# A change to a kernel

A Trainium2 kernel in raw Bass. Each change is traced through the code before it is run; then its result is given, and at the end why.

## The inputs

From the reference program:

~~~python
kernel_name = 'mk_flamingo_gated_d2_seqx_r8_7bd7d8'
~~~

The reference program's inputs, by name, type and shape:

~~~text
x: float32 [4, 256, 256]
ctx_2048: float32 [4, 256, 256]
g_xattn: float32 [2]
g_ffn: float32 [2]
L0_ffn_gate_w: float32 [256, 8]
L0_ffn_w1: float32 [8, 256, 128]
L0_ffn_b1: float32 [8, 128]
L0_ffn_w2: float32 [8, 128, 256]
L0_ffn_b2: float32 [8, 256]
L0_ffn_shared_w1: float32 [256, 256]
L0_ffn_shared_b1: float32 [256]
L0_ffn_shared_w2: float32 [256, 256]
L0_ffn_shared_b2: float32 [256]
L1_ffn_rw1: float32 [256, 128]
L1_ffn_rw2: float32 [128, 8]
L1_ffn_w1: float32 [8, 256, 1024]
L1_ffn_b1: float32 [8, 1024]
L1_ffn_w2: float32 [8, 1024, 256]
L1_ffn_b2: float32 [8, 256]
~~~

## The kernel

This version passes the check below. Parts that the changes do not touch are left out, as marked.

~~~python
from contextlib import ExitStack
import numpy as np
import concourse.bass as bass
from concourse import mybir
F32 = mybir.dt.float32
BF16 = mybir.dt.bfloat16
F16 = mybir.dt.float16
I32 = mybir.dt.int32
U32 = mybir.dt.uint32
ALU = mybir.AluOpType
ACT = mybir.ActivationFunctionType
AX = mybir.AxisListType
P = 128
# ... lines 14 to 17 left out
X_SCALE = 256.0
W_SCALE = 64.0
G_SCALE = 16.0
# ... lines 21 to 25 left out
    def __init__(self, sem, step=1):
        self.sem, self.step, self.n = sem, step, 0
# ... lines 28 to 31 left out
def flamingo(nc, x, ctx, ctx_t, gates2, gate_w, w1a, b1a, w2a, b2a, rw1, rw2, w1d, b1d, w2d, b2d, out):
    N, D = x.shape
    T = N // P
    KC = D // P
    E = gate_w.shape[2]
    B = 4
    S = N // B
    HT = T // 2
    CA = w1a.shape[1]
    with ExitStack() as stack:
        def sb(name, shape, dt):
            return stack.enter_context(nc.sbuf_tensor(name, shape, dt))
        def sem(name):
            return stack.enter_context(nc.semaphore(name))
        HEADS = 16
        DH = D // HEADS
        ROWS = len(Q_PART) * DH
        HID = w1d.shape[3]
        HC8 = HID // P
        PAIRS = 2 * N
        TILES = PAIRS // P + E - 1
# ... lines 53 to 55 left out
        ROW = D + E
        token_rows = nc.dram_tensor("token_rows", [N, ROW], U32).ap()
        k_parts = nc.dram_tensor("k_parts", [3, D, N], BF16).ap()
        W1_ = sb("W1", [P, 64 * 256], F32)
        arena = sb("arena", [P, 113 * 256], F32)
        def at(kb, shape, dt):
            size = 1
            for n in shape:
                size *= n
            words = size * mybir.dt.size(dt) // 4
            o = int(kb * 256)
            v = arena[:, o:o + words].bitcast(dt) if dt != F32 else arena[:, o:o + words]
            if len(shape) == 1:
                return v
            names = "abcd"[:len(shape)]
            return v.rearrange(f"p ({' '.join(names)}) -> p {' '.join(names)}",
                               **{c: n for c, n in zip(names, shape)})
        X = sb("X", [P, T, D], F32)
# ... lines 74 to 78 left out
        tg = sb("tg", [P, 4], F32)
# ... lines 80 to 86 left out
        KS = W1_[:, 48 * 256:60 * 256].bitcast(BF16).rearrange("p (s k n) -> p s k n", s=3, k=KC)
        KR = W1_[:, 40 * 256:48 * 256].rearrange("p (k n) -> p k n", k=KC)
# ... lines 89 to 100 left out
        after = sb("after", [P, P], F32)
        ones = sb("ones", [P, P], F32)
# ... lines 103 to 111 left out
        WM = sb("WM", [P, 2, 2, HEADS], F32)
# ... lines 113 to 118 left out
        STG = sb("STG", [P, 2, HID], F32)
# ... lines 120 to 123 left out
        RHL = at(92, [2, N], F16)
        GROUPS, LANE = 4, 32
        GB16 = at(96, [HC8, E, LANE], F16)
# ... lines 127 to 129 left out
        XR = at(106, [2, ROW], U32)
        W1S = [at(72, [2, KC, HID], F16), at(80, [2, KC, HID], F16),
               STG[:, :, :].rearrange("p i n -> p (i n)").bitcast(F16)
               .rearrange("p (s k n) -> p s k n", s=2, k=KC)]
        XRH = XR.rearrange("p q w -> p (q w)").bitcast(F16).rearrange("p (q w) -> p q w", q=2)[:, :, 0:2 * D]
        XRG = XR.rearrange("p q w -> p (q w)").bitcast(F32).rearrange("p (q w) -> p q w", q=2)[:, :, D:ROW]
        XT = at(108.25, [2, KC, 2, P], F16)
# ... lines 137 to 155 stand in the diff
        WS = sb("WS", [P, 2], F32)
        GD = at(64, [2, HID], F32)
        GDL = at(88, [2, 2, HID], F16)
        RW1R = at(97.5, [KC, P], F32)
        RW1 = at(111, [2, KC, P], F16)
        RW2R = sb("RW2R", [P, E], F32)
        RW2 = sb("RW2", [P, 2, E], F16)
        B1D = sb("B1D", [P, E, HC8], F32)
        GB = sb("GB", [P, E, HC8], F32)
        GBH = sb("GBH", [P, E, HC8], F16)
# ... lines 166 to 197 stand in the diff
        XR1 = W1_[:, 4 * 256:8 * 256].rearrange("p (t d) -> p t d", t=HT)
        XQ = W1_[:, 8 * 256:10 * 256].bitcast(BF16).rearrange("p (t d) -> p t d", t=HT)
        XQT = W1_[:, 10 * 256:12 * 256].bitcast(BF16).rearrange("p (k n) -> p k n", k=KC)
        VC = W1_[:, 12 * 256:16 * 256].rearrange("p (k n) -> p k n", k=KC)
# ... lines 202 to 224 left out
        sxw = sb("sxw", [P, T, 2, KC], F32)
        logits = LG
# ... lines 227 to 234 stand in the diff
        gates = sb("gates", [P, T, E + 1], F32)
        gates_t = at(107, [N], F32)[0:E + 1]
# ... lines 237 to 239 left out
        bank = [stack.enter_context(nc.psum_tensor(f"bank{i}", [P, 512], F32)) for i in range(8)]
# ... lines 241 to 316 left out
        s_pv = sem("values_product")
# ... lines 318 to 324 left out
        s_dw_small = sem("d_small_weights_landed")
        s_stg = [sem(f"weights_landed{i}") for i in range(2)]
        s_wscaled = sem("weights_scaled")
        s_whi = sem("weights_high")
        s_wlo = sem("weights_low")
        s_wlate = sem("late_weights_low")
        s_dconst = sem("d_constants_made")
        s_rw = sem("router_weights_split")
# ... lines 333 to 341 left out
        s_dlg = sem("router_logits")
        s_dl = sem("router_logits_less_max")
# ... lines 344 to 349 stand in the diff
        s_inv = sem("slot_tokens_product")
        s_gi = sem("slot_rows_ready")
        s_dwe = sem("expert_weights_of_tokens")
        s_rows = sem("token_rows_stored")
        s_fold = sem("group_fold_made")
        s_cg = sem("idle_outputs_by_group")
# ... lines 356 to 360 left out
        s_gb16 = sem("gelu_of_b1_spread")
        s_ce = sem("idle_outputs_product")
        s_ce_sb = sem("idle_outputs_in_sbuf")
        s_coef = sem("coefficients_ready")
# ... lines 365 to 382 left out
        ROUTED = [sum(c < E for _, c in UNITS[:n + 1]) for n in range(2 * CA)]
        SPLIT_AFTER = {2 * CA - 9: 3, 2 * CA - 7: 4, 2 * CA - 5: 5, 2 * CA - 3: 6, 2 * CA - 2: 7, 2 * CA - 1: 8}
        DOWN_BANK = (7, 5, 6, 4, 5, 6, 4, 5)
        BLOCKS = 4 * E
        ORDER = ([("w1", e) for e in range(E - 1)] + [("w2", e) for e in range(E // 2, E)]
                 + [("w1", E - 1), ("w2", 0), ("w2", 1), ("w2", 3), ("w2", 2)])
        EARLY, MIDDLE, LATE = 2 * (E - 1), 2 * (E - 1) + E, 2 * (E - 1) + E + 4
# ... lines 390 to 395 stand in the diff
            if which == "w1":
                return w1d[:, e, half], W1[:, e, 0, half], W1[:, e, 1, half]
            cs = slice(half * HC8 // 2, (half + 1) * HC8 // 2)
            flat = lambda a: a.rearrange("p c d -> p (c d)")
            return flat(w2d[:, e, cs]), W2[:, e, cs, 0], W2[:, e, cs, 1]
        @block.sync
        def _(sp):
            def load_weights(i):
                if i >= 2:
                    sp.wait_ge(s_wlo, i - 1)
                sp.dma_start(STG[:, i % 2], weight_block(i)[0]).then_inc(s_stg[i % 2], 16)
            for h in range(2):
                sp.dma_start(X[:, h * HT:(h + 1) * HT, :],
                             x[h * HT * P:(h + 1) * HT * P, :].rearrange("(t p) d -> p t d", p=P)
                             ).then_inc(s_x[h], 16)
            sp.dma_start(WRAW, w1a.rearrange("p c k h -> p (c k h)")).then_inc(s_w1raw, 16)
            sp.dma_start(W2A, w2a).then_inc(s_w2raw, 16)
            sp.dma_start(B9[:, :], b2a).then_inc(s_w2raw, 16)
            sp.dma_start(CN, ctx.rearrange("(t p) d -> p t d", p=P)).then_inc(s_ctx, 16)
            for i in range(2):
                load_weights(i)
            sp.wait_ge(s_zero, 1)
            sp.dma_start(out[N:N + P, :], HV[:, 0]).then_inc(s_fill, 16)
            sp.wait_ge(s_kparts, 1)
# ... lines 420 to 422 left out
            sp.wait_ge(s_kparts_out, 16 * KC)
# ... lines 424 to 431 left out
            sp.wait_ge(s_up, 2 * CA)
# ... lines 433 to 435 left out
            def load_minus_max(b):
                sp.wait_ge(s_nms, b + 1)
                for s in range(1, 3):
                    sp.dma_start(QST[b % 2][ROWS + s:ROWS + s + 1], NMS[s * HEADS:(s + 1) * HEADS, :]
                                 ).then_inc(s_nmrow, 16)
            load_minus_max(0)
            for i in range(12, EARLY + 2):
                load_weights(i)
            load_minus_max(1)
            for i in range(EARLY + 2, EARLY + 4):
                load_weights(i)
            for b in range(2, B):
                sp.wait_ge(s_p2, 12 * (b - 1))
                load_k_stack(b)
                for i in range(EARLY + 2 * b, EARLY + 2 * b + 2):
                    load_weights(i)
# ... lines 452 to 468 stand in the diff
                e = sp.value_load(EID[0:1, bass.ds(j, 1)], min_val=0, max_val=E - 1)
                sp.dma_start(W1S[r].rearrange("p s k n -> p (s k n)"),
                             W1[:, e].rearrange("p s k n -> p (s k n)")).then_inc(s_w1s[r], 16)
            sp.wait_ge(s_eid, 1)
            sp.wait_ge(s_wlo, BLOCKS - 2)
            for r in range(2):
                load_tile_weights(r, r, first=True)
            sp.wait_ge(s_wlate, 2)
# ... lines 477 to 479 left out
            for h in range(2):
                sp.wait_ge(s_base_used, HT * (h + 1))
                sp.dma_start(out[h * HT * P:(h + 1) * HT * P, :].rearrange("(t p) d -> p t d", p=P),
                             X[:, h * HT:(h + 1) * HT, :]).then_inc(s_out, 16)
            with sp.Fori(0, LOOPS) as i:
                for r in range(UNROLL):
                    load_tile_weights(UNROLL * i + HEAD + 2 + r, (2 + r) % 3)
            sp.wait_ge(s_out, 32)
        @block.gpsimd
        def _(pool):
            nc.gpsimd.memset(ident[:, :], 0.0).then_inc(s_pool, 1)
            nc.gpsimd.memset(neg_half[:, :], -0.5).then_inc(s_const, 1)
            nc.gpsimd.iota(iota_e[:, :], [[1, E]], base=0, channel_multiplier=0,
                           allow_small_or_imprecise_dtypes=True).then_inc(s_const, 1)
            pool.wait_ge(s_pool, 1)
            nc.gpsimd.affine_select(out=ident[:, :], in_=ident[:, :], compare_op=ALU.not_equal,
                                    fill=1.0, base=0, pattern=[[-1, P]],
                                    channel_multiplier=1).then_inc(s_const, 1)
# ... lines 498 to 502 left out
            nc.gpsimd.memset(ones[:, :], 1.0).then_inc(s_pool, 1)
            nc.gpsimd.iota(hidden_n[:, :], [[-P, 2]], base=S - 1, channel_multiplier=-1,
                           allow_small_or_imprecise_dtypes=True).then_inc(s_masks, 1)
            nc.gpsimd.memset(floor[:, :], CAUSAL_FILL).then_inc(s_pool, 1)
            pool.wait_ge(s_pool, 4)
            nc.gpsimd.affine_select(out=neg_mask[:, :], in_=neg_mask[:, :], compare_op=ALU.is_ge, fill=NEVER,
                                    base=0, pattern=[[-1, P]], channel_multiplier=1).then_inc(s_masks, 1)
            nc.gpsimd.affine_select(out=after[:, :], in_=ones[:, :], compare_op=ALU.is_gt, fill=0.0,
                                    base=0, pattern=[[-1, P]], channel_multiplier=1).then_inc(s_masks, 1)
            nc.gpsimd.affine_select(out=floor[:, 1:2], in_=floor[:, 1:2], compare_op=ALU.not_equal, fill=-3e38,
                                    base=1 - P, pattern=[[0, 1]], channel_multiplier=1).then_inc(s_masks, 1)
# ... lines 514 to 540 left out
            for k, n in pieces:
                ins = nc.gpsimd.tensor_tensor(KS[:, 2, k, n], KR[:, k, n], KS[:, 1, k, n], ALU.subtract)
            ins.then_inc(s_kparts, 1)
            def weights_low(i):
                _, hi, lo = weight_block(i)
                pool.wait_ge(s_whi, i + 1)
                for c in range(HID // D):
                    src = STG[:, i % 2, c * D:(c + 1) * D]
                    h, l = ((a[:, c * D:(c + 1) * D] if len(hi.shape) == 2 else a[:, c]) for a in (hi, lo))
                    ins = nc.gpsimd.tensor_tensor(l, src, h, ALU.subtract)
                ins.then_inc(s_wlo, 1)
# ... lines 552 to 568 left out
            pool.wait_ge(s_wlo, 9)
# ... lines 570 to 572 left out
            for i in range(9, 11):
                weights_low(i)
            for g in range(2, 4):
                estimate_rstd(4 + g, g, 2)
            for b in range(B):
                if b:
                    hidden_share(b)
                if b == B - 1:
                    estimate_rstd(10, 2, 2)
                for i in C_BLOCKS[b]:
                    if b == B - 2 and i == C_BLOCKS[b][-1]:
                        for g in range(2):
                            estimate_rstd(8 + g, g, 2)
# ... lines 586 to 595 stand in the diff
            nc.gpsimd.iota(iota_p[:, :], [[1, P]], base=0, channel_multiplier=0,
                           allow_small_or_imprecise_dtypes=True).then_inc(s_dconst, 1)
            nc.gpsimd.iota(iota_slot[:, :], [[P, TILES]], base=0, channel_multiplier=0,
                           allow_small_or_imprecise_dtypes=True).then_inc(s_dconst, 1)
            nc.gpsimd.iota(token1[:, :], [[P, T]], base=1, channel_multiplier=1,
                           allow_small_or_imprecise_dtypes=True).then_inc(s_dconst, 1)
# ... lines 602 to 608 stand in the diff
                    pool.wait_ge(s_xt_ps, j - 1)
                    pool.wait_ge(s_ws, j - 1)
                pool.indirect_dma_start(XR[:, j % 2], None, token_rows[:, :],
                                        bass.IndirectOffsetOnAxis(ap=GI[:, j:j + 1], axis=0)
                                        ).then_inc(s_xr[j % 2], 16)
            def add_to_out(j):
# ... lines 615 to 617 left out
                else:
                    pool.wait_ge(s_gi, 2)
                    pool.wait_ge(s_out, 32)
                    pool.wait_ge(s_fill, 16)
                pool.indirect_dma_start(out[:, :], bass.IndirectOffsetOnAxis(ap=SI[:, j:j + 1], axis=0),
                                        YS[:, j % 2], None, compute_op=ALU.add).then_inc(s_sc, 16)
            pool.wait_ge(s_rows, 16 * 3)
            pool.wait_ge(s_gi, 1)
# ... lines 626 to 631 left out
            pool.wait_ge(s_sc, 16 * TILES)
        @block.scalar
        def _(act):
# ... lines 635 to 640 left out
            nc.scalar.activation(tg[:, :], g_raw[:, :], ACT.Tanh).then_inc(s_tg, 1)
            def scale_ctx(h):
# ... lines 643 to 646 left out
                for k in range(KC):
                    for i in range(HT):
                        ins = nc.scalar.activation(VC[:, k, i * P:(i + 1) * P],
                                                   CT[:, k, (h * HT + i) * P:(h * HT + i + 1) * P], ACT.Copy,
                                                   scale=rw[:, h, k, i:i + 1])
                ins.then_inc(s_vc, 1)
# ... lines 653 to 704 left out
            def weights_split(i):
                weights_scale(i)
                weights_high(i)
# ... lines 708 to 788 left out
            def hidden_weight(b):
# ... lines 790 to 792 left out
                nc.scalar.activation(WM[:, b % 2].rearrange("p i h -> p (i h)"),
                                     WZ[:, b % 2].rearrange("p i h -> p (i h)"), ACT.Exp,
                                     scale=0.25).then_inc(s_wm, 1)
            def exponentials(b, u):
                n = 12 * b + u
                act.wait_ge(s_p2, n + 1)
                if n >= 6:
                    act.wait_ge(s_pv, (n - 6) // 3 + 1)
                nc.scalar.activation(PT[:, n % 6], s2_bank[n % 2][:, :], ACT.Exp, scale=0.25).then_inc(s_pt, 1)
            def store_o(b, j):
                act.wait_ge(s_pv, 4 * b + 2 * j + 2)
# ... lines 804 to 825 left out
            for b in range(B):
                steps = [(f, i) for i in C_BLOCKS[b] for f in (weights_scale, weights_high)]
                for u in range(12):
                    if b + 1 < B and 1 <= u < 5:
                        store_q(b + 1, u - 1)
                    exponentials(b, u)
                    if b == B - 1 and u < HT:
                        row_high(u)
                    if b == B - 1 and u in (7, 10):
                        rows_t_out(u // 10)
                    if u == 8:
                        store_o(b, 0)
# ... lines 838 to 850 stand in the diff
                if t == HT + 2:
                    for i in D_BLOCKS[:2]:
                        weights_split(i)
                row_high(t)
                if t == HT:
                    for src, dst in ((RW1R.rearrange("p k h -> p (k h)"), RW1[:, 0].rearrange("p k h -> p (k h)")),
                                     (RW2R[:, :], RW2[:, 0])):
                        act.wait_ge(s_dw_small, 64)
                        nc.scalar.activation(dst, src, ACT.Copy, scale=W_SCALE).then_inc(s_rwh, 1)
            for j in range(2, 4):
                rows_t_out(j)
            for h in range(2):
# ... lines 863 to 874 stand in the diff
                act.wait_ge(s_xr[q], 16 * m + 16)
# ... lines 876 to 879 left out
                for hb in range(2):
                    for c in range(4 * hb, 4 * hb + 4):
# ... lines 882 to 884 left out
                        ins = nc.scalar.activation(x, x, ACT.Gelu, bias=B1D[:, e, c:c + 1],
                                                   scale=1.0 / (X_SCALE * W_SCALE))
                    ins.then_inc(s_dg, 1)
                for hb in range(2):
# ... lines 889 to 891 left out
                    nc.scalar.activation(GDL[:, q, 0, hb * 512:(hb + 1) * 512], GD[:, q, hb * 512:(hb + 1) * 512],
                                         ACT.Copy, scale=G_SCALE).then_inc(s_dgh, 1)
            def low_out(j, q, first=False):
# ... lines 895 to 898 left out
                nc.scalar.activation(YS[:, q], bank[6 + q][:, D:2 * D], ACT.Copy,
                                     scale=WS[:, q:q + 1]).then_inc(s_ysa, 1)
            act.wait_ge(s_eid, 1)
# ... lines 902 to 914 left out
        def _(pe):
# ... lines 916 to 1205 left out
            for t in range(T):
                pe.wait_ge(s_rhl, t // HT + 1)
                for n, (a, b) in enumerate(passes):
                    mm = nc.tensor.matmul(bank[6][:, t * E:(t + 1) * E], RHL[:, a, t * P:(t + 1) * P], RW2[:, b],
# ... lines 1210 to 1246 stand in the diff
                    mm = nc.tensor.transpose(bank[1 if t < HT else 6][0:3 * E, (t % HT) * P:(t % HT + 1) * P],
                                             COEF[:, t], ident[:, :])
                mm.then_inc(s_cf_ps, 1)
# ... lines 1250 to 1274 left out
            def tile_up(j, q, r, m, first=False):
                pe.wait_ge(s_xt, j + 1)
                pe.wait_ge(s_w1s[r], 16 * m + 16)
                for hb in range(UP_BANKS):
                    if not first:
                        pe.wait_ge(s_dadd, UP_BANKS * j + hb - UP_BANKS + 1)
                    for c in (2 * hb, 2 * hb + 1):
                        o = up_bank[hb][:, (c % 2) * 2 * P:(c % 2 + 1) * 2 * P]
                        for k in range(KC):
# ... lines 1284 to 1286 left out
                            mm = nc.tensor.matmul(o[:, 0:P], W1S[r][:, 1, k, c * P:(c + 1) * P], XT[:, q, k, 0],
                                                  start=False, stop=(k == KC - 1), skip_group_check=True)
                    mm.then_inc(s_dup, 1)
            def tile_down(j, q, e, first=False):
# ... lines 1291 to 1296 left out
                for hb in range(2):
                    pe.wait_ge(s_dgl, 2 * j + hb + 1)
                    for c in range(4 * hb, 4 * hb + 4):
                        nc.tensor.matmul(bank[6 + q][:, :], GDL[:, q, 0, c * P:(c + 1) * P],
                                         W2[:, e, c].rearrange("p s d -> p (s d)"), start=(c == 0), stop=False,
                                         skip_group_check=True)
                        mm = nc.tensor.matmul(bank[6 + q][:, 0:D], GDL[:, q, 1, c * P:(c + 1) * P],
# ... lines 1304 to 1309 stand in the diff
                e = expert_of(j)
# ... lines 1311 to 1318 stand in the diff
                if j:
                    tile_down(j - 1, (j - 1) % 2, e_before, first=True)
# ... lines 1321 to 1331 left out
            for j in range(TAIL, TILES):
# ... lines 1333 to 1340 left out
        def _(dve):
            done = Count(s_dve)
            def step(instruction):
                dve.wait_ge(s_dve, done.on(instruction))
            def mark(instruction):
                return done.on(instruction)
            def here():
                dve.wait_ge(s_dve, done.n)
            v = nc.vector
            def ln_variance(h, n, size=HT):
# ... lines 1351 to 1357 left out
                v.tensor_scalar(ve[:, ts], mv[:, ts, 1], EPS, None, ALU.add).then_inc(s_ve, 1)
# ... lines 1359 to 1651 left out
            for b in range(B):
# ... lines 1653 to 1662 left out
                if b == B - 2:
                    for g in range(2):
                        ln_variance(g, 8 + g, 2)
                    dve.wait_ge(s_qt_ps, 4 * B)
# ... lines 1667 to 1681 left out
            v.scalar_tensor_tensor(out=RW1[:, 1].rearrange("p k h -> p (k h)"),
                                   in0=RW1R.rearrange("p k h -> p (k h)"), scalar=W_SCALE,
                                   in1=RW1[:, 0].rearrange("p k h -> p (k h)"),
                                   op0=ALU.mult, op1=ALU.subtract).then_inc(s_rw, 1)
            v.scalar_tensor_tensor(out=RW2[:, 1], in0=RW2R[:, :], scalar=W_SCALE, in1=RW2[:, 0],
                                   op0=ALU.mult, op1=ALU.subtract).then_inc(s_rw, 1)
            for h in range(2):
                dve.wait_ge(s_rg, h + 1)
                hi, lo = (RHL[:, s, h * 512:(h + 1) * 512] for s in range(2))
                src = R32[:, h * 512:(h + 1) * 512]
                step(v.tensor_scalar(hi, src, G_SCALE, None, ALU.mult))
# ... lines 1693 to 1779 stand in the diff
                    dve.wait_ge(s_dup, UP_BANKS * (j - 1))
# ... lines 1781 to 1801 stand in the diff
                                ALU.mult).then_inc(s_cg_sb, 1)
                dve.wait_ge(s_cf_ps, 1)
# ... lines 1804 to 1808 left out
            def add_idle_shares():
                for t in range(T):
                    dve.wait_ge(s_base, t // 2 + 1)
                    v.scalar_tensor_tensor(out=X[:, t], in0=bank[7 if t % 4 < 2 else 1][:, t % 2 * D:(t % 2 + 1) * D],
                                           scalar=tg[:, 3:4], in1=X[:, t], op0=ALU.mult,
                                           op1=ALU.add).then_inc(s_base_used, 1)
            def add_halves(j, q, first=False):
# ... lines 1816 to 1818 left out
                for hb in range(UP_BANKS):
# ... lines 1820 to 1822 left out
                    v.tensor_reduce(half, o, AX.X, ALU.add).then_inc(s_dadd, 1)
            def split_hidden(j, q, hb):
                dve.wait_ge(s_dgh, 2 * j + hb + 1)
                hi, lo = (GDL[:, q, s, hb * 512:(hb + 1) * 512] for s in range(2))
                v.scalar_tensor_tensor(out=lo, in0=GD[:, q, hb * 512:(hb + 1) * 512], scalar=G_SCALE, in1=hi,
                                       op0=ALU.mult, op1=ALU.subtract).then_inc(s_dgl, 1)
            def tile_out(j, q):
                dve.wait_ge(s_ysa, j + 1)
                v.scalar_tensor_tensor(out=YS[:, q], in0=bank[6 + q][:, 0:D], scalar=WS[:, q:q + 1], in1=YS[:, q],
                                       op0=ALU.mult, op1=ALU.add).then_inc(s_ys, 1)
# ... lines 1833 to 1903 left out
~~~

## The check

Each version is built for the chip and then run in the instruction-level simulator with its race detector on. The run must end, and the outputs must be finite and agree with the reference within bounds. A version can fail by a data race, a semaphore race, a deadlock, NaN or inf, wrong values, a read of memory that it has not written, or a refusal by the build. The simulator fills memory that was never written with NaN and refuses most reads of bytes that still belong to an earlier tile.

## Change 1, to the kernel above

~~~diff
--- before.py
+++ after.py
@@ -137,19 +137,16 @@
         YS = at(110.25, [2, D], F32)
         AOH = at(88, [2 * T, P], F16)
         BOH = at(92, [2 * T, TILES], F16)
-        E01 = at(93, [2 * T, TILES], F32)
         EOF_ = at(94.5, [TILES, E], F32)
-        GIF = at(95.25, [TILES], F32)
         SIZ = at(95.375, [TILES], F32)
-        SIF = at(95.5, [TILES], F32)
         iota_p = sb("iota_p", [P, P], F16)
         iota_slot = sb("iota_slot", [P, TILES], F32)
         token1 = sb("token1", [P, T], F32)
         spare1 = sb("spare1", [P, 1], F32)
         fold = sb("fold", [P, 2 * E], F32)
-        SMOD = sb("SMOD", [P, 2, T], U32)
-        SMODF = sb("SMODF", [P, 2, T], F32)
-        SDIVF = sb("SDIVF", [P, 2, T], F32)
+        SMOD = sb("SMOD", [P, T, 2], U32)
+        SMODF = sb("SMODF", [P, T, 2], F32)
+        SDIVF = sb("SDIVF", [P, T, 2], F32)
         DWE = at(95.75, [T, E], F32)
         GI = sb("GI", [P, TILES], U32)
         SI = sb("SI", [P, TILES], U32)
@@ -166,32 +163,28 @@
         GBL = sb("GBL", [P, E, HC8], F16)
         before_b = sb("before_b", [P, P], BF16)
         ones_b = sb("ones_b", [P, P], BF16)
-        iota_tile = sb("iota_tile", [P, TILES], F32)
-        iota_full = sb("iota_full", [P, T], F32)
         LG = at(112, [T, E], F32)
         LM = sb("LM", [P, T], F32)
-        PR = at(112.25, [T, E], F32)
+        GAP = at(93, [T, E + 1], F32)
+        PR = at(93.5, [T, E + 1], F32)
+        RS = sb("RS", [P, T], F32)
         DTOP = sb("DTOP", [P, T, 8], F32)
         DTOPI = sb("DTOPI", [P, T, 8], U32)
         DTOPF = sb("DTOPF", [P, T, 2], F32)
         M01 = at(112.5, [T, 2, E], F32)
         M01B = sb("M01B", [P, T, 2, E], BF16)
         MSB = sb("MSB", [P, T, E], BF16)
-        NE01 = sb("NE01", [P, 2, E], F32)
-        NE = sb("NE", [P, E], F32)
-        USED = sb("USED", [P, E, T], F32)
-        NT = sb("NT", [P, E], F32)
-        ENDT = sb("ENDT", [P, E], F32)
-        BASE = sb("BASE", [P, E], F32)
+        NT = sb("NT", [P, E], U32)
+        ENDT = sb("ENDT", [P, E + 1], F32)
         SLOTQ = sb("SLOTQ", [P, T, E], F32)
-        SLOTM = sb("SLOTM", [P, 2, T, E], F32)
-        SLOTF = sb("SLOTF", [P, 2, T], F32)
-        SLOT = sb("SLOT", [P, 2, T], U32)
+        SLOTM = sb("SLOTM", [P, T, 2, E], F32)
+        SLOT = sb("SLOT", [P, T, 2], U32)
+        IDLE = at(94, [T, 2, E], F32)
         EIDF = sb("EIDF", [P, TILES], F32)
         EID = sb("EID", [P, TILES], I32)
         ACTV = sb("ACTV", [P, 2, E], F32)
         COEF = sb("COEF", [P, T, 3 * E], F32)
-        CF = sb("CF", [P, 2, T, E], F32)
+        CF = sb("CF", [P, T, 2, E], F32)
         WKD = sb("WKD", [P, 2, T], F32)
         CT = W1_[:, 24 * 256:32 * 256].rearrange("p (k n) -> p k n", k=KC)
         XC = W1_[:, 0:4 * 256].rearrange("p (t d) -> p t d", t=HT)
@@ -227,8 +220,8 @@
         top = DTOP
         topi = DTOPI
         topf = DTOPF
-        mask0 = CF[:, 0]
-        mask1 = CF[:, 1]
+        mask0 = CF[:, :, 0]
+        mask1 = CF[:, :, 1]
         z12 = sb("z12", [P, T], F32)
         th = sb("th", [P, T], F32)
         wk = WKD
@@ -344,6 +337,9 @@
         s_ex = sem("router_exponentials")
         s_m = sem("choice_masks")
         s_rank = sem("ranks_counted")
+        s_ne01 = sem("choices_counted")
+        s_warm = sem("exponential_table_loaded")
+        s_gbz = sem("gelu_spread_cleared")
         s_slot = sem("slots_ready")
         s_eid = sem("tile_experts_ready")
         s_onehot = sem("slot_one_hots_ready")
@@ -390,6 +386,7 @@
         C_BLOCKS = [range(EARLY - 3, EARLY + 2), range(EARLY + 2, EARLY + 5), range(EARLY + 5, MIDDLE),
                     range(MIDDLE, MIDDLE + 4)]
         SPLIT_FROM = (2, 2, 2, 4)
+        SPLIT_UNTIL = (12, 12, 12, 8)
         D_BLOCKS = range(MIDDLE + 4, BLOCKS)
         def weight_block(i):
             (which, e), half = ORDER[i // 2], i % 2
@@ -452,17 +449,20 @@
                 load_minus_max(b)
             for i in range(MIDDLE, D_BLOCKS[0]):
                 load_weights(i)
-            for i in D_BLOCKS:
-                load_weights(i)
-            for h in range(2):
+            def store_token_rows(h):
                 sp.wait_ge(s_dhl, HT * (h + 1))
                 sp.wait_ge(s_dhhi, HT * (h + 1))
                 sp.dma_start(token_rows[h * HT * P:(h + 1) * HT * P, 0:D].rearrange("(t p) w -> p t w", p=P),
                              DHL[:, h * HT:(h + 1) * HT].rearrange("p t s d -> p t (s d)").bitcast(U32)
                              ).then_inc(s_rows, 16)
-            sp.wait_ge(s_dwe, 1)
-            sp.dma_start(token_rows[:, D:ROW].rearrange("(t p) e -> p t e", p=P),
-                         DWE[:, :, :].bitcast(U32)).then_inc(s_rows, 16)
+            for i in D_BLOCKS[:2]:
+                load_weights(i)
+            store_token_rows(0)
+            for i in D_BLOCKS[2:4]:
+                load_weights(i)
+            store_token_rows(1)
+            for i in D_BLOCKS[4:]:
+                load_weights(i)
             def load_tile_weights(j, r, first=False):
                 if not first:
                     sp.wait_ge(s_dup, UP_BANKS * (j - 2))
@@ -586,10 +586,7 @@
                     weights_low(i)
                 if b == 0:
                     hidden_share(b)
-            nc.gpsimd.iota(iota_tile[:, :], [[1, TILES]], base=0, channel_multiplier=0,
-                           allow_small_or_imprecise_dtypes=True).then_inc(s_dconst, 1)
-            nc.gpsimd.iota(iota_full[:, :], [[P, T]], base=0, channel_multiplier=0,
-                           allow_small_or_imprecise_dtypes=True).then_inc(s_dconst, 1)
+            nc.gpsimd.memset(ENDT[:, 0:1], 0.0).then_inc(s_dconst, 1)
             nc.gpsimd.tensor_copy(ones_b[:, :], ones[:, :]).then_inc(s_dconst, 1)
             nc.gpsimd.affine_select(out=before_b[:, :], in_=ones[:, :], compare_op=ALU.is_gt, fill=0.0,
                                     base=0, pattern=[[1, P]], channel_multiplier=-1).then_inc(s_dconst, 1)
@@ -602,7 +599,11 @@
             nc.gpsimd.iota(spare1[:, :], [[1, 1]], base=N + 1, channel_multiplier=1,
                            allow_small_or_imprecise_dtypes=True).then_inc(s_dconst, 1)
             estimate_rstd(11, 3, 2)
-            for i in D_BLOCKS[:-2]:
+            for i in D_BLOCKS[:2]:
+                weights_low(i)
+            pool.wait_ge(s_pv, 4 * B)
+            nc.gpsimd.memset(GB16.rearrange("p c e x -> p (c e x)").bitcast(F32), 0.0).then_inc(s_gbz, 1)
+            for i in D_BLOCKS[2:-2]:
                 weights_low(i)
             def gather_rows(j):
                 if j >= 2:
@@ -838,13 +839,15 @@
                     if u == 10 and b + 1 < B:
                         store_minus_max(b + 1)
                         hidden_weight(b + 1)
-                    if steps and u >= SPLIT_FROM[b]:
+                    if steps and SPLIT_FROM[b] <= u < SPLIT_UNTIL[b]:
                         f, i = steps.pop(0)
                         f(i)
                 store_o(b, 1)
                 if b + 2 < B:
                     repeat_parts(b + 2)
             act.dma_start(RW1R, rw1).then_inc(s_dw_small, 16)
+            for i in C_BLOCKS[B - 1][2:]:
+                weights_split(i)
             act.wait_ge(s_hv, T)
             act.dma_start(B24[2 * E:3 * E, :], b2d).then_inc(s_dw_small, 16)
             for t in range(HT, T):
@@ -863,12 +866,18 @@
                 act.wait_ge(s_r, h + 1)
                 nc.scalar.activation(R32[:, h * 512:(h + 1) * 512], bank[4 + h][:, :], ACT.Gelu,
                                      scale=1.0 / (X_SCALE * W_SCALE)).then_inc(s_rg, 1)
+                (weights_high if h else weights_scale)(D_BLOCKS[2])
+            nc.scalar.activation(WM[:, 0, 0, 0:2], tg[:, 0:2], ACT.Exp).then_inc(s_warm, 1)
+            act.wait_ge(s_dl, 2)
+            act.wait_ge(s_warm, 1)
+            nc.scalar.activation(PR[:, :, :], GAP[:, :, :], ACT.Exp,
+                                 scale=1.0 / (G_SCALE * W_SCALE)).then_inc(s_ex, 1)
             nc.scalar.activation(GB[:, :, :], B1D[:, :, :], ACT.Gelu).then_inc(s_gb, 1)
-            weights_split(D_BLOCKS[2])
-            act.wait_ge(s_dl, 1)
-            nc.scalar.activation(PR[:, :, :], LG[:, :, :], ACT.Exp,
-                                 scale=1.0 / (G_SCALE * W_SCALE)).then_inc(s_ex, 1)
-            for i in D_BLOCKS[3:]:
+            weights_split(D_BLOCKS[3])
+            act.wait_ge(s_dwe, 1)
+            act.dma_start(token_rows[:, D:ROW].rearrange("(t p) e -> p t e", p=P),
+                          DWE[:, :, :].bitcast(U32)).then_inc(s_rows, 16)
+            for i in D_BLOCKS[4:]:
                 weights_split(i)
             def tile_gelu(j, q, m, first=False):
                 e = act.value_load(EID[0:1, bass.ds(j, 1)], min_val=0, max_val=E - 1)
@@ -1210,37 +1219,45 @@
                                           start=(n == 0), stop=(n == 2))
             mm.then_inc(s_dlg, 1)
             pe.wait_ge(s_m, 1)
-            pe.wait_ge(s_dconst, 8)
+            pe.wait_ge(s_dconst, 7)
+            for t in range(T):
+                nc.tensor.matmul(bank[5][:, 0:E], ones_b[:, :], MSB[:, t], start=t == 0, stop=t == T - 1)
             rank = bank[4][:, 0:T * E]
             nc.tensor.matmul(rank, before_b[:, :], MSB[:, :, :].rearrange("p t e -> p (t e)"),
                              start=True, stop=False, skip_group_check=True)
             for t in range(T - 1):
-                nc.tensor.matmul(rank[:, (t + 1) * E:].rearrange("p (t e) -> p t e", e=E), ones_b[:, :],
-                                 MSB[:, t:t + 1].broadcast_to([P, T - 1 - t, E]), start=False,
-                                 stop=t == T - 2, skip_group_check=True)
+                mm = nc.tensor.matmul(rank[:, (t + 1) * E:].rearrange("p (t e) -> p t e", e=E), ones_b[:, :],
+                                      MSB[:, t:t + 1].broadcast_to([P, T - 1 - t, E]), start=False,
+                                      stop=t == T - 2, skip_group_check=True)
+            mm.then_inc(s_rank, 1)
+            pe.wait_ge(s_m, 2)
             for t in range(T):
-                mm = nc.tensor.matmul(bank[5][:, 0:2 * E], ones_b[:, :],
+                mm = nc.tensor.matmul(bank[3][:, 0:2 * E], ones_b[:, :],
                                       M01B[:, t].rearrange("p k e -> p (k e)"), start=t == 0, stop=t == T - 1)
-            mm.then_inc(s_rank, 1)
-            pe.wait_ge(s_onehot, 3)
+            mm.then_inc(s_ne01, 1)
             for i in range(2 * T):
-                mm = nc.tensor.matmul(bank[6][:, 0:TILES], AOH[:, i], BOH[:, i], start=i == 0, stop=i == 2 * T - 1)
+                if i % 4 == 0:
+                    pe.wait_ge(s_onehot, 2 + i // 4)
+                mm = nc.tensor.matmul(bank[6][:, T * E:T * E + TILES], AOH[:, i], BOH[:, i],
+                                      start=i == 0, stop=i == 2 * T - 1)
             mm.then_inc(s_inv, 1)
-            def idle_outputs():
-                pe.wait_ge(s_gb16, 2)
-                pe.wait_ge(s_wlo, BLOCKS - 2)
-                pe.wait_ge(s_wlate, 2)
-                for n in range(E // GROUPS):
+            def idle_outputs(n):
+                if n:
+                    pe.wait_ge(s_gb16, 2)
+                    pe.wait_ge(s_wlo, BLOCKS - 2)
+                else:
+                    pe.wait_ge(s_wlate, 2)
+                if True:
                     for c in range(HC8):
                         for s in range(2):
                             for g in range(GROUPS):
                                 e = E // GROUPS * g + n
                                 mm = nc.tensor.matmul(bank[7][LANE * g:LANE * (g + 1), 0:D], GB16[:, c, e], W2[:, e, c, s],
-                                                 start=(n == 0 and c == 0 and s == 0),
-                                                 stop=(n == 1 and c == HC8 - 1 and s == 1),
+                                                 start=(n == 1 and c == 0 and s == 0),
+                                                 stop=(n == 0 and c == HC8 - 1 and s == 1),
                                                  skip_group_check=True)
-                                if e == E - 1 and c == HC8 - 1 and s == 1:
-                                    mm.then_inc(s_cg, 1)
+                if n == 0:
+                    mm.then_inc(s_cg, 1)
             def transpose_coefficients():
                 pe.wait_ge(s_coef, 1)
                 for t in range(T):
@@ -1304,6 +1321,8 @@
                                               W2[:, e, c, 0], start=False, stop=(c == HC8 - 1),
                                               skip_group_check=True)
                 mm.then_inc(s_dd, 1)
+            idle_outputs(1)
+            transpose_coefficients()
             pe.wait_ge(s_eid, 1)
             transpose_tile(0, 0, 0, first=True)
             for j in range(HEAD):
@@ -1311,8 +1330,7 @@
                 tile_up(j, j % 2, j % 3, j // 3, first=j == 0)
                 transpose_tile(j + 1, (j + 1) % 2, (j + 1) // 2)
                 if j == 0:
-                    idle_outputs()
-                    transpose_coefficients()
+                    idle_outputs(0)
                     fold_groups()
                 if j == 1:
                     idle_shares()
@@ -1693,87 +1711,85 @@
                 v.scalar_tensor_tensor(out=lo, in0=src, scalar=G_SCALE, in1=hi,
                                        op0=ALU.mult, op1=ALU.subtract).then_inc(s_rhl, 1)
             dve.wait_ge(s_dlg, 1)
-            step(v.tensor_copy(LG[:, :, :].rearrange("p t e -> p (t e)"), bank[6][:, 0:T * E]))
-            step(v.tensor_reduce(LM[:, :], LG[:, :, :], AX.X, ALU.max))
-            v.tensor_tensor(LG[:, :, :], LG[:, :, :], LM[:, :].unsqueeze(2).broadcast_to([P, T, E]),
+            logit = bank[6][:, 0:T * E].rearrange("p (t e) -> p t e", e=E)
+            for t in range(T):
+                mark(v.max(DTOP[:, t], logit[:, t]))
+            here()
+            v.tensor_tensor(GAP[:, :, 0:E], logit, DTOP[:, :, 0:1].broadcast_to([P, T, E]),
                             ALU.subtract).then_inc(s_dl, 1)
-            dve.wait_ge(s_ex, 1)
-            step(v.tensor_reduce(LM[:, :], PR[:, :, :], AX.X, ALU.add))
-            step(v.reciprocal(LM[:, :], LM[:, :]))
-            step(v.tensor_tensor(PR[:, :, :], PR[:, :, :], LM[:, :].unsqueeze(2).broadcast_to([P, T, E]), ALU.mult))
+            v.tensor_tensor(GAP[:, :, E], DTOP[:, :, 1], DTOP[:, :, 0], ALU.subtract).then_inc(s_dl, 1)
             for t in range(T):
-                mark(v.max(DTOP[:, t], PR[:, t]))
+                mark(v.max_index(DTOPI[:, t], DTOP[:, t], logit[:, t]))
             here()
-            for t in range(T):
-                mark(v.max_index(DTOPI[:, t], DTOP[:, t], PR[:, t]))
-            here()
-            step(v.tensor_copy(DTOPF[:, :, :], DTOPI[:, :, 0:2]))
             for k in range(2):
                 mark(v.tensor_tensor(M01[:, :, k], iota_e[:, :].unsqueeze(1).broadcast_to([P, T, E]),
-                                     DTOPF[:, :, k:k + 1].broadcast_to([P, T, E]), ALU.is_equal))
+                                     DTOPI[:, :, k:k + 1].broadcast_to([P, T, E]), ALU.is_equal))
             here()
-            mark(v.tensor_copy(M01B[:, :, :, :].rearrange("p t k e -> p (t k e)"),
-                               M01[:, :, :, :].rearrange("p t k e -> p (t k e)")))
             v.tensor_tensor(MSB[:, :, :], M01[:, :, 0], M01[:, :, 1], ALU.add).then_inc(s_m, 1)
-            here()
-            for k in range(2):
-                mark(v.tensor_scalar(WKD[:, k], DTOP[:, :, k], tg[:, 3:4], 1.0 / (G_SCALE * W_SCALE),
-                                     ALU.mult, ALU.mult))
-            here()
-            for k in range(2):
-                mark(v.tensor_tensor(SLOTM[:, k], M01[:, :, k], WKD[:, k].unsqueeze(2).broadcast_to([P, T, E]), ALU.mult))
-            here()
-            v.tensor_tensor(DWE[:, :, :], SLOTM[:, 0], SLOTM[:, 1], ALU.add).then_inc(s_dwe, 1)
-            dve.wait_ge(s_dwe, 1)
+            v.tensor_copy(M01B[:, :, :, :].rearrange("p t k e -> p (t k e)"),
+                          M01[:, :, :, :].rearrange("p t k e -> p (t k e)")).then_inc(s_m, 1)
+            dve.wait_ge(s_ex, 1)
+            step(v.tensor_reduce(LM[:, :], PR[:, :, 0:E], AX.X, ALU.add))
+            step(v.reciprocal(DTOPF[:, :, 0], LM[:, :]))
+            mark(v.tensor_tensor(DTOPF[:, :, 1], PR[:, :, E], DTOPF[:, :, 0], ALU.mult))
+            step(v.tensor_scalar(RS[:, :], DTOPF[:, :, 0], tg[:, 3:4], 1.0 / (G_SCALE * W_SCALE), ALU.mult, ALU.mult))
+            v.tensor_tensor(DWE[:, :, :], PR[:, :, 0:E], RS[:, :].unsqueeze(2).broadcast_to([P, T, E]),
+                            ALU.mult).then_inc(s_dwe, 1)
             dve.wait_ge(s_rank, 1)
-            step(v.tensor_copy(NE01[:, :, :].rearrange("p k e -> p (k e)"), bank[5][:, 0:2 * E]))
-            step(v.tensor_tensor(NE[:, :], NE01[:, 0], NE01[:, 1], ALU.add))
-            dve.wait_ge(s_dconst, 8)
-            step(v.tensor_tensor(USED[:, :, :], NE[:, :].unsqueeze(2).broadcast_to([P, E, T]),
-                                 iota_full[:, :].unsqueeze(1).broadcast_to([P, E, T]), ALU.is_gt))
-            step(v.tensor_reduce(NT[:, :], USED[:, :, :], AX.X, ALU.add))
-            step(v.tensor_tensor_scan(ENDT[:, :], ones[:, 0:E], NT[:, :], 0.0, ALU.mult, ALU.add))
-            step(v.tensor_tensor(BASE[:, :], ENDT[:, :], NT[:, :], ALU.subtract))
-            step(v.tensor_scalar(BASE[:, :], BASE[:, :], float(P), None, ALU.mult))
+            step(v.tensor_scalar(NT[:, :], bank[5][:, 0:E], float(P - 1), None, ALU.add))
+            step(v.tensor_scalar(NT[:, :], NT[:, :], 0xFF80, None, ALU.bitwise_and))
+            dve.wait_ge(s_dconst, 7)
+            step(v.tensor_tensor_scan(ENDT[:, 1:E + 1], ones[:, 0:E], NT[:, :], 0.0, ALU.mult, ALU.add))
             step(v.tensor_tensor(SLOTQ[:, :, :], bank[4][:, 0:T * E].rearrange("p (t e) -> p t e", e=E),
-                                 BASE[:, :].unsqueeze(1).broadcast_to([P, T, E]), ALU.add))
-            for k in range(2):
-                mark(v.tensor_tensor(SLOTM[:, k], M01[:, :, k], SLOTQ[:, :, :], ALU.mult))
-            here()
-            step(v.tensor_reduce(SLOTF[:, :, :], SLOTM[:, :, :, :], AX.X, ALU.add))
-            step(v.tensor_copy(SLOT[:, :, :], SLOTF[:, :, :]))
+                                 ENDT[:, 0:E].unsqueeze(1).broadcast_to([P, T, E]), ALU.add))
+            step(v.tensor_tensor(SLOTM[:, :, :, :], M01[:, :, :, :],
+                                 SLOTQ[:, :, :].unsqueeze(2).broadcast_to([P, T, 2, E]), ALU.mult))
+            with nc.allow_low_precision("slot numbers are below 2 ** 12"):
+                step(v.tensor_reduce(SLOT[:, :, :], SLOTM[:, :, :, :], AX.X, ALU.add))
             step(v.tensor_scalar(SMOD[:, :, :], SLOT[:, :, :], P - 1, None, ALU.bitwise_and))
-            step(v.tensor_copy(SMODF[:, :, :], SMOD[:, :, :]))
-            step(v.tensor_tensor(SDIVF[:, :, :], SLOTF[:, :, :], SMODF[:, :, :], ALU.subtract))
-            flat2 = lambda a: a[:, :, :].rearrange("p k t -> p (k t)")
-            step(v.tensor_tensor(E01, iota_slot[:, :].unsqueeze(1).broadcast_to([P, 2 * T, TILES]),
-                                 flat2(SDIVF).unsqueeze(2).broadcast_to([P, 2 * T, TILES]), ALU.is_equal))
-            v.tensor_tensor(AOH, iota_p[:, :].unsqueeze(1).broadcast_to([P, 2 * T, P]),
-                            flat2(SMODF).unsqueeze(2).broadcast_to([P, 2 * T, P]), ALU.is_equal).then_inc(s_onehot, 1)
-            for k in range(2):
-                v.tensor_tensor(BOH[:, k * T:(k + 1) * T], E01[:, k * T:(k + 1) * T],
-                                token1[:, :].unsqueeze(2).broadcast_to([P, T, TILES]), ALU.mult).then_inc(s_onehot, 1)
-            step(v.tensor_tensor(EOF_, iota_tile[:, :].unsqueeze(2).broadcast_to([P, TILES, E]),
-                                 ENDT[:, :].unsqueeze(1).broadcast_to([P, TILES, E]), ALU.is_ge))
+            mark(v.tensor_copy(SMODF[:, :, :], SMOD[:, :, :]))
+            step(v.tensor_tensor(SDIVF[:, :, :], SLOT[:, :, :], SMOD[:, :, :], ALU.subtract))
+            flat2 = lambda a: a[:, :, :].rearrange("p t k -> p (t k)")
+            v.tensor_tensor(BOH, iota_slot[:, :].unsqueeze(1).broadcast_to([P, 2 * T, TILES]),
+                            flat2(SDIVF).unsqueeze(2).broadcast_to([P, 2 * T, TILES]), ALU.is_equal).then_inc(s_onehot, 1)
+            for i in range(2 * T):
+                ins = v.tensor_scalar(AOH[:, i], iota_p[:, :], SMODF[:, i // 2, i % 2:i % 2 + 1],
+                                      token1[:, i // 2:i // 2 + 1], ALU.is_equal, ALU.mult)
+                if i % 4 == 3:
+                    ins.then_inc(s_onehot, 1)
+            step(v.tensor_tensor(EOF_, iota_slot[:, :].unsqueeze(2).broadcast_to([P, TILES, E]),
+                                 ENDT[:, 1:E + 1].unsqueeze(1).broadcast_to([P, TILES, E]), ALU.is_ge))
             step(v.tensor_reduce(EIDF[:, :], EOF_, AX.X, ALU.add))
-            step(v.tensor_scalar(EIDF[:, :], EIDF[:, :], float(E - 1), None, ALU.min))
-            v.tensor_copy(EID[:, :], EIDF[:, :]).then_inc(s_eid, 1)
+            v.tensor_scalar(EID[:, :], EIDF[:, :], float(E - 1), None, ALU.min).then_inc(s_eid, 1)
             dve.wait_ge(s_inv, 1)
-            slot_token1 = bank[6][:, 0:TILES]
-            step(v.tensor_scalar(GIF, slot_token1, -1.0, 0.0, ALU.add, ALU.max))
-            v.tensor_copy(GI[:, :], GIF).then_inc(s_gi, 1)
+            slot_token1 = bank[6][:, T * E:T * E + TILES]
+            v.tensor_scalar(GI[:, :], slot_token1, -1.0, 0.0, ALU.add, ALU.max).then_inc(s_gi, 1)
             step(v.tensor_scalar(SIZ, slot_token1, 0.0, spare1[:, 0:1], ALU.is_equal, ALU.mult))
-            step(v.scalar_tensor_tensor(out=SIF, in0=slot_token1, scalar=-1.0, in1=SIZ,
-                                        op0=ALU.add, op1=ALU.add))
-            v.tensor_copy(SI[:, :], SIF).then_inc(s_gi, 1)
+            v.scalar_tensor_tensor(out=SI[:, :], in0=slot_token1, scalar=-1.0, in1=SIZ,
+                                   op0=ALU.add, op1=ALU.add).then_inc(s_gi, 1)
             dve.wait_ge(s_gb, 1)
             step(v.tensor_scalar(GBH[:, :, :], GB[:, :, :], G_SCALE, None, ALU.mult))
             step(v.scalar_tensor_tensor(out=GBL[:, :, :], in0=GB[:, :, :], scalar=G_SCALE, in1=GBH[:, :, :],
                                         op0=ALU.mult, op1=ALU.subtract))
-            step(v.memset(GB16.rearrange("p c e x -> p (c e x)").bitcast(F32), 0.0))
+            dve.wait_ge(s_gbz, 1)
             for s, part in enumerate((GBH, GBL)):
                 spread = GB16.rearrange("p c e x -> p c (e x)")[:, :, s * E::LANE + 1]
                 v.tensor_copy(spread, part[:, :, :].rearrange("p e c -> p c e")).then_inc(s_gb16, 1)
+            dve.wait_ge(s_ne01, 1)
+            step(v.tensor_scalar(ACTV[:, :, :].rearrange("p k e -> p (k e)"), bank[3][:, 0:2 * E], 0.0, None, ALU.is_gt))
+            chosen = DTOPF[:, :, :].unsqueeze(3).broadcast_to([P, T, 2, E])
+            mark(v.tensor_tensor(SLOTM[:, :, :, :], M01[:, :, :, :], chosen, ALU.mult))
+            step(v.tensor_tensor(CF[:, :, :, :], ACTV[:, :, :].unsqueeze(1).broadcast_to([P, T, 2, E]), chosen, ALU.mult))
+            step(v.tensor_tensor(IDLE[:, :, :, :], CF[:, :, :, :], SLOTM[:, :, :, :], ALU.subtract))
+            for r in range(2):
+                mark(v.tensor_tensor(COEF[:, :, r * E:(r + 1) * E], IDLE[:, :, 0], IDLE[:, :, 1], ALU.add))
+            v.tensor_tensor(COEF[:, :, 2 * E:3 * E], CF[:, :, 0], CF[:, :, 1], ALU.add).then_inc(s_coef, 1)
+            here()
+            for i in D_BLOCKS[-2:]:
+                _, hi, lo = weight_block(i)
+                dve.wait_ge(s_whi, i + 1)
+                v.tensor_tensor(lo, STG[:, i % 2].rearrange("p (c d) -> p c d", d=D), hi,
+                                ALU.subtract).then_inc(s_wlate, 1)
             def rows_t(j, q, first=False):
                 dve.wait_ge(s_xt_ps, j + 1)
                 if not first:
@@ -1781,21 +1797,6 @@
                 v.tensor_copy(XT[:, q].rearrange("p k s n -> p (k s n)"),
                               bank[0][:, :].bitcast(F16)[:, q * 4 * P:(q + 1) * 4 * P]).then_inc(s_xt, 1)
             rows_t(0, 0, first=True)
-            step(v.tensor_scalar(ACTV[:, :, :], NE01[:, :, :], 0.0, None, ALU.is_gt))
-            for k in range(2):
-                step(v.tensor_scalar(CF[:, k], M01[:, :, k], -1.0, 1.0, ALU.mult, ALU.add))
-                step(v.tensor_tensor(CF[:, k], CF[:, k], ACTV[:, k].unsqueeze(1).broadcast_to([P, T, E]), ALU.mult))
-                step(v.tensor_tensor(CF[:, k], CF[:, k], DTOP[:, :, k:k + 1].broadcast_to([P, T, E]), ALU.mult))
-                step(v.tensor_tensor(SLOTM[:, k], M01[:, :, k], DTOP[:, :, k:k + 1].broadcast_to([P, T, E]), ALU.mult))
-            for r in range(2):
-                mark(v.tensor_tensor(COEF[:, :, r * E:(r + 1) * E], CF[:, 0], CF[:, 1], ALU.add))
-            step(v.tensor_tensor(SLOTQ[:, :, :], SLOTM[:, 0], SLOTM[:, 1], ALU.add))
-            v.tensor_tensor(COEF[:, :, 2 * E:3 * E], COEF[:, :, 0:E], SLOTQ[:, :, :], ALU.add).then_inc(s_coef, 1)
-            for i in D_BLOCKS[-2:]:
-                _, hi, lo = weight_block(i)
-                dve.wait_ge(s_whi, i + 1)
-                v.tensor_tensor(lo, STG[:, i % 2].rearrange("p (c d) -> p c d", d=D), hi,
-                                ALU.subtract).then_inc(s_wlate, 1)
             def idle_outputs_out():
                 dve.wait_ge(s_cg, 1)
                 v.tensor_scalar(BX[:, :], bank[7][:, 0:D], 1.0 / (G_SCALE * W_SCALE), None,
~~~

### Trace

1. Hunks in order.
- Arena: `E01`, `GIF`, `SIF` go. `GAP` at 93, `PR` at 93.5, `IDLE` at 94. `SMOD`, `SMODF`, `SDIVF`, `SLOT`, `SLOTM`, `CF` become token-major, `NT` is U32, `ENDT` is E+1 wide.
- Semaphores `s_ne01`, `s_warm`, `s_gbz` are new; `SPLIT_UNTIL` is new.
- SP: D block loads interleave with the token row stores, and the `DWE` store moves to ACT.
- Pool: two iotas go, an `ENDT` memset comes, and the `GB16` memset moves here from DVE.
- ACT: splits are reordered, a warm Exp is added, the router Exp reads `GAP`.
- PE: counts go to bank 5 and bank 3, the slot product to bank 6 at column 64; `idle_outputs` is halved and `idle_outputs(1)` moved earlier, as is `transpose_coefficients`.
- DVE: router and slot arithmetic rewritten; coefficients and late lows come before `rows_t(0)`.

2. Sizes. `STG` viewed as `[2, KC, HID]` F16 gives KC=2, D=256. Two 512-wide halves give HID=1024, HC8=8. `E // GROUPS` passes 0 and 1 give E=8. `RHL` split into two 512s gives N=1024, T=8, TILES=16+7=23. EARLY=14, MIDDLE=22, D_BLOCKS=26..31.

3. Do the new arena buffers collide? `GAP` holds 288 B: 93 to 93.28. `PR` reaches 93.78. `IDLE` holds 512 B: 94 to 94.5. `EOF_` holds 736 B: 94.5 to 95.22. `BOH` spans 92 to 92.72, `DWE` 95.75 to 96. All lie inside `RHL` (92 to 96), whose last readers are the logit matmuls; `dve.wait_ge(s_dlg, 1)` orders them. `GDL` (88 to 96) is written only after `s_dup`, hence after `s_xt` from `rows_t(0)`, which follows the coefficients on DVE.

4. Counts. `s_dconst`: the ENDT memset, `ones_b`, `before_b`, `iota_p`, `iota_slot`, `token1`, `spare1` make 7, and both waits ask 7. `s_onehot`: BOH gives 1, AOH at i=3, 7, 11, 15 gives 2 to 5; PE waits 2, 3, 4, 5 at i=0, 4, 8, 12. `s_rows`: two SP stores and one ACT store make 48, which Pool waits for in full.

5. Does the loading order lock up? b=3 pops steps at u=4..7: scale and high of 22 and 23. `C_BLOCKS[B - 1][2:]` then covers 24 and 25. Load 28 needs `s_wlo` 27, which is Pool's low of block 26. ACT scales 28 after the first Gelu. Load 30 needs `s_wlo` 29, given by block 28's low after the second Gelu's `weights_high`. Load 31 needs 30, given by block 29's low, and ACT splits 29 before waiting `s_dwe`. `s_dwe` needs `s_ex`, already issued. DVE waits `s_whi` 32, which no later DVE work blocks. No cycle shows.

6. Idle outputs. n=1 uses experts 1, 3, 5, 7; the late blocks 30 and 31 are w2 of expert 2, used in n=0 behind `s_wlate` 2. Start sits on n=1 and stop on n=0, each group in its own quadrant. The Trainium skill's PSUM page makes the clear bank × quadrant, so the four starts do not harm each other.

7. PSUM. Bank 3 counts are read before `rows_t(0)`, so `tile_up(0)` comes later through `s_xt`. Banks 4 and 5 are read behind `s_rank`, whose increment is on a later PE matmul. The slot product starts a new group in bank 6, but `max_index` has finished with the logits before `s_onehot`. The coefficient transposes into bank 6 wait for `s_coef`, after `slot_token1` is read.

8. Arithmetic. Max and argmax of raw logits choose what the softmax chose. `RS` is the reciprocal sum times the gate; unchosen columns of `DWE` are not the tile's expert for a real token, and padding goes to the spare rows. `(count + 127) & 0xFF80` rounds up to 128, and `iota_slot` in steps of 128 matches `ENDT` in slots. AOH carries token1 up to 1024, exact in F16. ACTV·p − M01·p equals the former idle term, since a chosen expert is active. Both pointer scalars in the AOH instruction are F32. `mask0` is now strided; its uses are in left-out lines.

9. Warm Exp writes `WM[:, 0, 0, 0:2]`. ACT has waited for block 28's load, which waits on Pool's low of block 26, after the `hidden_share` calls. That is ordered for Pool's reads.

10. The moved memset. `GB16` is `at(96, [HC8, E, LANE], F16)`: 2048 elements, 4 KiB, 96 to 100. `RW1R = at(97.5, [KC, P], F32)`: 1 KiB, 97.5 to 98.5. The memset covers `RW1R` entirely. Who reads `RW1R`? ACT does at `t == HT`, and DVE in `v.scalar_tensor_tensor(out=RW1[:, 1]..., in0=RW1R...)` with `s_rw`. Formerly DVE did both the read and the memset, and in program order.

11. What orders Pool's memset now? `weights_low` waits only `s_whi`, here up to 28, and then comes `pool.wait_ge(s_pv, 4 * B)`. `s_whi` 28 comes from ACT at `t == HT + 2`, after ACT's own read of `RW1R` at `t == HT`. So ACT's read and the DMA into `RW1R` are closed. `s_pv` counts attention products and precedes that.

12. Does either wait imply DVE's read? It would need ACT to wait, between t=4 and block 27's high, on something DVE raises after that read. Printed ACT waits are `s_hv` T and `s_dw_small` 64, both earlier than or unrelated to it. SP's loads 26 and 27 wait `s_wlo` only. The bodies of `row_high` and `weights_scale` are left out, as is DVE's wait before the read. `s_rw` has its natural reader in PE, and no printed Pool or ACT line waits on it. `dve.wait_ge(s_gbz, 1)` orders the memset before the spread, not after the read.

13. Does DVE's read come late? It stands after the whole batch loop. If row lows precede it, rows 6 and 7 even depend on ACT work after block 27. Pool can then reach the memset with DVE still to read, and zeros would make RW1's low part wrong. Engines are ordered only by semaphores, so this pair stands open.

14. Weighing. Counts, banks, deadlock and arithmetic close. The open place is Pool's write of `GB16` against DVE's read of `RW1R`, same bytes, with no printed chain between them. The left-out bodies of `row_high` and `weights_scale` could hold one, though nothing suggests it. The forecast is a data race reported on 97.5 to 98.5 of the arena.

Verdict before the run: it fails with a data race (chance of passing: 36 in 100).

### Result

The version failed with a data race.

~~~text
RaceCondition: Single-core race (core 0)
READ(arena) without proper synchronization with prior op WRITE(arena) which is Pool instruction #179, but this READ is only synchronized with Pool instructions through #170.
Prior Instruction I-666 :  PL Memset wait:S[values_product]>=16 out=[dt.float32@arena_set+24576:[[28928, 128], [1, 1024]]] mode=Const constant=0  update:S[gelu_spread_cleared]++1
Current Instruction I-6654 : DVE TensorScalarPtr wait:S[d_small_weights_landed]>=64 out=[dt.float16@arena_set+57088:[[57856, 128], [1, 256]]] in=[dt.float32@arena_set+24960:[[28928, 128], [1, 256]], 64, dt.float16@arena_set+56832:[[57856, 128], [1, 256]]] op0=AluOpType.mult reverse0=False op1=AluOpType.subtract reverse1=False apply_transpose=False is_tensor_scalar_addr=False is_scalar_tensor_tensor=True is_tensor_tensor_scan=False negate_second_output=False  update:S[router_weights_split]++1
~~~

## Trying a fix

Steps 10 to 13 found it. Pool's memset writes arena words 24576 to 25599; the DVE read covers 24960 to 25215, `RW1R`. `values_product` >= 16 does not order them. Pool must wait for `s_rw`, which DVE raises after that read.

~~~diff
--- before.py
+++ after.py
@@ -603,4 +603,5 @@
                 weights_low(i)
             pool.wait_ge(s_pv, 4 * B)
+            pool.wait_ge(s_rw, 2)
             nc.gpsimd.memset(GB16.rearrange("p c e x -> p (c e x)").bitcast(F32), 0.0).then_inc(s_gbz, 1)
             for i in D_BLOCKS[2:-2]:
~~~

Both printed `s_rw` increments follow on DVE with the read of `RW1R`, so a wait for 2 puts the memset after it. Pool has then finished the lows of 26 and 27, so loads 28 and 29 can go, and DVE asks for `s_gbz` much later: no cycle shows. The risks are another buffer between 96 and 100 in left-out lines, or a second race, such as on the warm `WM` write, that the first one hid. Chance of passing: 77 in 100.

The patched version passed the check.

The run confirms that a Pool wait for `s_rw` at 2 orders the memset behind DVE's read of `RW1R`, with no deadlock and no second race; the patched version was not run on a chip. It cures the fault and keeps the memset on Pool. It gives up the overlap of the memset with DVE's work up to the second `s_rw` increment.

## Why change 1 failed

The rule comes from the Trainium skill's overview: the engines run in parallel, and only semaphores order one against another. Before the change the `GB16` memset stood later than the read of `RW1R` on DVE's own queue, with `step` waits between, and that protected the read.

A chip could be harmed (not run): if the memset lands first, the low part becomes 0 minus `RW1[:, 0]` and cancels the high part of the router weights.

The trace in hindsight. The forecast was right. Steps 10 to 12 decided it, and they hold on the overlap, on ACT's read and on the missing chain from DVE's read. Step 12 rested on the left-out bodies of `row_high` and `weights_scale`, and step 13 guessed with "If row lows precede it". The message settles the first: the read is not synchronised with the memset. It does not say whether row lows precede the read, and the race does not need that. It also shows a wait on the read, `d_small_weights_landed` at 64, where step 12 spoke of a left-out wait. The failing run does not test the closings on deadlock, banks and arithmetic in steps 5 to 8; the pass of the patched version, which adds only one Pool wait, is consistent with them.

To carry over. When a write over an overlaid buffer moves to another engine, list every reader and writer of the older tenant of those bytes. For each one, also one on the same engine as the moved write, find what orders it before that write (a semaphore chain or an explicit drain), including those that shared the old engine's queue.
